# A change to a kernel

A Trainium2 kernel in raw Bass. Each change is traced through the code before it is run; then its result is given, and at the end why.

## The inputs

From the reference program:

~~~python
kernel_name = 'mk_xattn_ffn_d2_seqx_r4_6bf1f6'
~~~

The reference program's inputs, by name, type and shape:

~~~text
x: float32 [16, 128, 512]
ctx_2048: float32 [16, 128, 512]
L0_xattn_Wi: float32 [1536, 16]
L0_xattn_bi: float32 [16]
L0_xattn_Wf: float32 [1536, 16]
L0_xattn_bf: float32 [16]
L0_xattn_ln_scale: float32 [512]
L0_ffn_rms_weight: float32 [512]
L0_ffn_router_w: float32 [512, 8]
L0_ffn_w_gate: float32 [8, 512, 256]
L0_ffn_w_up: float32 [8, 512, 256]
L0_ffn_w_down: float32 [8, 256, 512]
L0_ffn_sw_gate: float32 [512, 256]
L0_ffn_sw_up: float32 [512, 256]
L0_ffn_sw_down: float32 [256, 512]
L1_xattn_q_w: float32 [512, 2048]
L1_xattn_q_b: float32 [2048]
L1_xattn_k_w: float32 [512, 2048]
L1_xattn_k_b: float32 [2048]
L1_xattn_v_w: float32 [512, 2048]
L1_xattn_v_b: float32 [2048]
L1_xattn_ki_w: float32 [512, 2048]
L1_xattn_ki_b: float32 [2048]
L1_xattn_vi_w: float32 [512, 2048]
L1_xattn_vi_b: float32 [2048]
L1_xattn_o_w: float32 [2048, 512]
L1_xattn_o_b: float32 [512]
L1_xattn_nq_s: float32 [2048]
L1_xattn_nkt_s: float32 [2048]
L1_xattn_nki_s: float32 [2048]
L1_ffn_weight: float32 [512, 512]
L1_ffn_bias: float32 [512]
~~~

## The kernel

This version passes the check below. Parts that the changes do not touch are left out, as marked.

~~~python
from contextlib import ExitStack
import numpy as np
import concourse.bass as bass
from concourse import mybir
F32 = mybir.dt.float32
F32R = mybir.dt.float32r
BF16 = mybir.dt.bfloat16
U32 = mybir.dt.uint32
ALU = mybir.AluOpType
ACT = mybir.ActivationFunctionType
AX = mybir.AxisListType.X
P = 128
B, S, D = 16, 128, 512
T = B * S
C = D // P
GB = 4
G = B // GB
N = GB * S
H0, DH0 = 16, 32
E, F = 8, 256
FC = F // P
TILES = 2 * T // P + E - 1
# ... lines 23 to 25 left out
FIRST = 1
class Own:
    def __init__(self, eng, sem):
        self.eng, self.sem, self.base, self.done, self.i, self.per = eng, sem, 0, 0, 0, 0
# ... lines 30 to 38 left out
class Phase:
# ... lines 40 to 49 left out
    def sb(self, name, shape, dt=F32):
        return self.stack.enter_context(self.nc.sbuf_tensor(f"{self.name}_{name}", shape, dt))
    def sem(self, name):
        self.sems.append(self.nc.alloc_semaphore(name=f"{self.name}_{name}"))
        return self.sems[-1]
    def hold(self, eng, sem):
        eng.sem_inc(sem, 1)
    def block(self):
        return self.stack.enter_context(self.nc.Block())
# ... lines 59 to 66 left out
        self.nc, self.K = nc, K
# ... lines 68 to 88 left out
        block = ph.block()
        @block.gpsimd
        def _(pool):
            nc.gpsimd.memset(K.ident[:], 0.0).then_inc(blank, 1)
            nc.gpsimd.memset(K.eps5[:], 1e-5)
            nc.gpsimd.memset(K.eps6[:], 1e-6)
            nc.gpsimd.memset(K.ones[:], 1.0).then_inc(blank, 1)
            pool.wait_ge(blank, 2)
            nc.gpsimd.affine_select(out=K.ident[:], in_=K.ident[:], compare_op=ALU.not_equal, fill=1.0,
                                    base=0, pattern=[[-1, P]], channel_multiplier=1).then_inc(made, 1)
            pool.wait_ge(made, 1)
# ... lines 100 to 103 left out
        sb, sem = ph.sb, ph.sem
# ... lines 105 to 108 left out
        bias = sb("bias", [64, 1])
# ... lines 110 to 119 left out
        loaded_w, loaded_ctx = sem("loaded_w"), sem("loaded_ctx")
        masks, own_dve, own_act, own_pool = sem("masks"), sem("own_dve"), sem("own_act"), sem("own_pool")
        wsum, xn_done = sem("wsum"), sem("xn_done")
        turned, xT_done, cT_done = sem("turned"), sem("xT_done"), sem("cT_done")
# ... lines 124 to 127 left out
        held_act = sem("held_act")
        block = ph.block()
        ps = K.ps
# ... lines 131 to 146 left out
        def _(pool):
            own = Own(pool, own_pool)
            nc.gpsimd.memset(w_gate[:], 0.0)
            nc.gpsimd.memset(bias[:], 0.0).then_inc(masks, 1)
            nc.gpsimd.memset(keep[:], 1.0)
            own(nc.gpsimd.memset(pen[:], 0.0))
            nc.gpsimd.memset(keep[:, :, 0:1], 0.0)
            nc.gpsimd.memset(pen[:, :, 0:1], -FAR).then_inc(masks, 1)
            pool.wait_ge(masks, 2)
# ... lines 156 to 163 left out
            def body(g, first):
                for c in range(C):
                    act.wait_ge(turned, FIRST + g * (2 * C) + c + 1)
                    ph.hold(act, held_act)
                    nc.scalar.activation(M.ctxT[:, c, bass.ds(g * N, N)], ps[:, c, :], ACT.Copy).then_inc(cT_done, 1)
                if not first:
                    softplus()
                    act.wait_ge(logf_done, g)
                act.wait_ge(fmin_done, g + 1)
                own(nc.scalar.activation(f_abs[32:64, :], ps[32:64, 6, :], ACT.Abs, bias=bias[32:64, :]))
# ... lines 174 to 214 left out
            def body(g, first):
                for c in range(C):
                    dve.wait_ge(turned, FIRST + g * (2 * C) + C + c + 1)
                    nc.vector.tensor_copy(M.xnT[:, c, bass.ds(g * N, N)], ps[:, 4 + c % 2, :]).then_inc(xT_done, 1)
                normalise(1 if first else within(nc, (g + 1) & (G - 1), G - 1))
                if not first:
                    decays(g - 1)
                dve.wait_ge(gates_done, g + 1)
                own(nc.vector.tensor_scalar(irow[:], ps[0:32, 6, :], bias[0:32, :], None, ALU.add))
                nc.vector.tensor_scalar(f_min[32:64, :], ps[32:64, 6, :], bias[32:64, :], 0.0, ALU.add, ALU.min
                                        ).then_inc(fmin_done, 1)
# ... lines 226 to 268 left out
def heads(nc, K, M, ctx_dram, ln_scale, blank_dram):
    PER = H0
    PAIRS = PER // 2
    RING = 4
    with Phase(nc, "heads") as ph:
        sb, sem = ph.sb, ph.sem
# ... lines 275 to 291 left out
        loaded_w, loaded_ctx, masks, pick_done = sem("loaded_w"), sem("loaded_ctx"), sem("masks"), sem("pick_done")
        own_dve, own_pool, ctx1_done, kT_done, qz_done = sem("own_dve"), sem("own_pool"), sem("ctx1_done"), sem("kT_done"), sem("qz_done")
        qk, gb, arg_done, dec_done, c_done, pv, h_done = (
            sem("qk"), sem("gb"), sem("arg_done"), sem("dec_done"), sem("c_done"), sem("pv"), sem("h_done"))
# ... lines 296 to 298 left out
        held_act, held_pool, held_pe, held_sp, held_dve = (
            sem("held_act"), sem("held_pool"), sem("held_pe"), sem("held_sp"), sem("held_dve"))
        def after(g, n):
            if n < PER:
                return g, n
            return ((g + 1) % G if isinstance(g, int) else within(nc, (g + 1) & (G - 1), G - 1)), n - PER
# ... lines 305 to 309 left out
        block = ph.block()
        ps = K.ps
# ... lines 312 to 333 left out
        def _(pool):
# ... lines 335 to 350 left out
            def values(g, count):
                pool.wait_ge(loaded_ctx, (count + 1) * 16)
                ph.hold(pool, held_pool)
                nc.gpsimd.tensor_copy(ctx1[:, bass.ds(half(g), 1), :, :, 0:DH0].rearrange("p a b h e -> p (a b h) e"),
                                      ctx[:].rearrange("p b (h e) -> p (b h) e", e=DH0)).then_inc(ctx1_done, 1)
            pool.wait_ge(loaded_w, 16)
            values(0, 0)
# ... lines 358 to 368 stand in the diff
                                        small[:, 5].unsqueeze(2).broadcast_to([P, GB * H0, DH0]),
                                        ALU.mult).then_inc(norm_done, 1)
                pool.wait_ge(norm_done, FIRST + g)
                ph.hold(pool, held_pool)
                out = sq[:].rearrange("p (b h) e -> p b (h e)", b=GB)
                own(nc.gpsimd.tensor_tensor(out, out, lnb[:].unsqueeze(1).broadcast_to([P, GB, D]), ALU.mult))
# ... lines 375 to 378 left out
        def _(act):
            act.wait_ge(masks, 1)
            act.wait_ge(qz_blank, 1)
            nc.scalar.activation(pick[:], ident2[:], ACT.Copy).then_inc(pick_done, 1)
            def keys(g, c):
                nc.scalar.activation(kT[:, c, :], M.ctxT[:, c, bass.ds(g * N, N)], ACT.Copy).then_inc(kT_done, 1)
            def query(g, h):
                c, j = divmod(h, 4)
                r = slice(32 * j, 32 * j + 32)
                nc.scalar.activation(qz[r, c % 2, j, :], M.xnT[r, c, bass.ds(g * N, N)], ACT.Copy).then_inc(qz_done, 1)
# ... lines 389 to 409 left out
            def square(g):
# ... lines 411 to 417 left out
            def body(g, first):
# ... lines 419 to 491 left out
            def body(g, first):
                for n in range(PER):
                    argument(g, n + 2)
                    decayed(g, n + 1, first)
                    if not first:
                        for at, step in ((2, divisor), (3, mean), (10, variance), (13, factor)):
                            if n == at:
                                step(g - 1)
# ... lines 500 to 537 left out
        def _(pe):
# ... lines 539 to 561 left out
            def outputs(g, n, first):
# ... lines 563 to 567 left out
                for b in range(GB):
                    at = (b * 2 + n % 2) * (DH0 + 1)
# ... lines 570 to 572 left out
                ins.then_inc(pv, 1)
            def body(g, first):
                for n in range(PER):
                    maxima(g, n + 2, first)
                    if n % 2 == 0:
                        scores(g, n + 2, first)
                    outputs(g, n, first)
# ... lines 580 to 585 left out
def mlstm(nc, K, ctx_dram, Wi, bi, Wf, bf, ln_scale, blank_dram):
    with Phase(nc, "mlstm") as ph:
        M = Gates()
        M.xcT = ph.sb("xcT", [P, 2, C, T])
        M.xnT, M.ctxT = M.xcT[:, 0], M.xcT[:, 1]
        M.nat = ph.sb("nat", [P, 2, G, GB, H0])
# ... lines 592 to 735 stand in the diff
        idx = sb("idx", [P, B, 8], U32)
        pos = sb("pos", [P, B, 2])
        row = sb("row", [P, B])
        chosen = sb("chosen", [P, 2, B, E])
        both = sb("both", [P, B, E])
        number = sb("number", [P, B, E])
        tile_number = sb("tile_number", [P, TILES + 1, E])
        tile_size = sb("tile_size", [P, E, B])
        before = sb("before", [P, P])
# ... lines 745 to 748 left out
        full = sb("full", [P, E, B])
        tiles = sb("tiles", [P, E])
        tiles_incl = sb("tiles_incl", [P, E])
        base = sb("base", [P, E])
        place = sb("place", [P, B, E])
        at = sb("at", [P, 2, B])
# ... lines 755 to 761 stand in the diff
        def _(pool):
            iota = lambda t, pattern: nc.gpsimd.iota(t[:], pattern=pattern, base=0, channel_multiplier=0,
                                                     allow_small_or_imprecise_dtypes=True)
            iota(number, [[0, B], [1, E]])
            iota(tile_number, [[1, TILES + 1], [0, E]])
            iota(tile_size, [[0, E], [P, B]])
            nc.gpsimd.memset(keep[:], 1.0).then_inc(blank, 1)
            nc.gpsimd.affine_select(out=before[:], in_=K.ones[:], compare_op=ALU.is_ge, fill=0.0, base=-1,
                                    pattern=[[1, P]], channel_multiplier=-1)
            pool.wait_ge(blank, 1)
            nc.gpsimd.memset(keep[:, :, 0:1], 0.0).then_inc(numbered, 1)
        @block.scalar
# ... lines 774 to 779 stand in the diff
            wide = lambda v: v.unsqueeze(2).broadcast_to([P, B, E])
            own(nc.vector.tensor_reduce(row[:], logits[:], AX, ALU.max))
            nc.vector.tensor_tensor(logits[:], logits[:], wide(row[:]), ALU.subtract).then_inc(shifted, 1)
            dve.wait_ge(exped, 1)
            own(nc.vector.tensor_reduce(row[:], logits[:], AX, ALU.add))
# ... lines 785 to 797 left out
            nc.vector.tensor_tensor(both[:], chosen[:, 0], chosen[:, 1], ALU.add).then_inc(both_done, 1)
# ... lines 799 to 825 left out
            own(nc.vector.tensor_copy(R.expert[:], whose[:]))
        @block.tensor
        def _(pe):
            pe.wait_ge(both_done, 1)
            pe.wait_ge(numbered, 1)
# ... lines 831 to 858 stand in the diff
                for j in range(2):
                    nc.gpsimd.indirect_dma_start(
                        out=rows_dram, out_offset=bass.IndirectOffsetOnAxis(ap=R.slot[:, j, b:b + 1], axis=0),
                        in_=normal[:, b, :], in_offset=None).then_inc(sorted_rows, 16)
            for b in range(B):
                scatter(b)
# ... lines 865 to 874 stand in the diff
                    if u:
                        act.wait_ge(hid_done, 2 * u + f - 1)
                    nc.scalar.activation(gated[:, f, :], ps[:, 2 * f, :], ACT.Silu).then_inc(silu_done, 1)
                for f in range(FC):
                    act.wait_ge(hid_done, 2 * u + f + 1)
                    if u >= 2:
                        act.wait_ge(down, 4 * (u - 1))
                    nc.scalar.activation(hl[:, u % 2, f, :], hid[:, f, :], ACT.Copy).then_inc(hl_done, 1)
        @block.vector
        def _(dve):
            def add(u):
                for b in range(GB):
                    dve.wait_ge(down, 4 * u + b + 1)
# ... lines 888 to 894 stand in the diff
            for u in range(G):
                for f in range(FC):
# ... lines 897 to 899 left out
                    nc.vector.tensor_tensor(hid[:, f, :], gated[:, f, :], ps[:, 2 * f + 1, :],
                                            ALU.mult).then_inc(hid_done, 1)
                for f in range(FC):
                    dve.wait_ge(hl_done, 2 * u + f + 1)
                    dve.wait_ge(hid_done, 2 * u + f + 1)
                    nc.vector.tensor_tensor(ht[:, u % 2, f, :], hid[:, f, :], hl[:, u % 2, f, :].bitcast(F32),
                                            ALU.subtract).then_inc(ht_done, 1)
# ... lines 907 to 910 left out
        def _(pe):
            def up(u):
                cols = slice(u * N, (u + 1) * N)
# ... lines 914 to 942 left out
def routed_experts(nc, K, R, rows_dram, y_dram, rms, weights):
    GU, DN = C * 2 * F, FC * D
    ACT_CUTS, DVE_CUTS, POOL_CUTS = 3, 3, 2
    with Phase(nc, "routed") as ph:
        sb, sem = ph.sb, ph.sem
        raw = sb("raw", [P, 4, GU + DN])
        wl = sb("wl", [P, 2, GU + DN], F32R)
        wt = sb("wt", [P, 2, GU + DN], F32R)
        h = sb("h", [P, 2, D])
        wcol = sb("wcol", [P, C])
        lead = sb("lead", [P, 2, C, P], F32R)
        trail = sb("trail", [P, 2, C, P], F32R)
# ... lines 955 to 959 left out
        raw_loaded = [sem(f"raw_loaded{k}") for k in range(4)]
# ... lines 961 to 963 left out
        col_loaded, wl_done, wt_done, turned, lead_done, trail_done = (
            sem("col_loaded"), sem("wl_done"), sem("wt_done"), sem("turned"), sem("lead_done"), sem("trail_done"))
        gu, silu_done, hid_done, hid_turned, hl_done, ht_done, down, y_done = (
            sem("gu"), sem("silu_done"), sem("hid_done"), sem("hid_turned"), sem("hl_done"), sem("ht_done"),
            sem("down"), sem("y_done"))
        own_lead, held_pool, held_act, held_sp = sem("own_lead"), sem("held_pool"), sem("held_act"), sem("held_sp")
        block = ph.block()
        ps = K.ps
# ... lines 972 to 1203 left out
def combine(nc, K, R, y_dram):
    RING = 4
    with Phase(nc, "combine") as ph:
# ... lines 1207 to 1210 left out
        block = ph.block()
        @block.scalar
        def _(act):
            row_stats.root(act)
        @block.gpsimd
        def _(pool):
            for b in range(B):
                if b >= RING:
                    pool.wait_ge(acc_done, b - RING + 1)
                for j in range(2):
                    nc.gpsimd.indirect_dma_start(
                        out=y[:, b % RING, j, :], out_offset=None, in_=y_dram,
                        in_offset=bass.IndirectOffsetOnAxis(ap=R.slot[:, j, b:b + 1], axis=0)
                    ).then_inc(fetched[b % RING], 16)
        @block.vector
        def _(dve):
            for b in range(B):
# ... lines 1228 to 1234 left out
                nc.vector.scalar_tensor_tensor(xb, y[:, b % RING, 1, :], R.weight[:, 1, b:b + 1], xb, ALU.mult, ALU.add
                                               ).then_inc(acc_done, 1)
                if b:
                    row_stats.batch(b - 1)
# ... lines 1239 to 1245 stand in the diff
        raw = sb("raw", [P, C, W2])
        wl = sb("wl", [P, 2, C, W2], F32R)
        wt = sb("wt", [P, 2, C, W2], F32R)
        bias = sb("bias", [P, H1])
        head = sb("head", [P, 2, T])
        sq = sb("sq", [P, 2, N])
        total = sb("total", [P, T])
        raw_loaded, bias_loaded, wl_done, wt_done = sem("raw_loaded"), sem("bias_loaded"), sem("wl_done"), sem("wt_done")
        product, head_done, sq_done, acc_done, held = sem("product"), sem("head_done"), sem("sq_done"), sem("acc_done"), sem("held")
        stored = [sem("stored0"), sem("stored1")]
        sums, std_done, own_dve, blank = sem("sums"), sem("std_done"), sem("own_dve"), sem("blank")
# ... lines 1257 to 1262 stand in the diff
            def load(pair):
                sp.dma_start(raw[:], w_dram[:, bass.ds(pair * W2, W2)].rearrange("(c p) n -> p c n", p=P)
                             ).then_inc(raw_loaded, 16)
            load(0)
            sp.dma_start(bias[:], b_dram.rearrange("(h p) -> p h", p=P), allow_slow_non_contiguous=True).then_inc(bias_loaded, 16)
            for tile, rows, by_element in ahead:
                sp.dma_start(tile, rows, allow_slow_non_contiguous=by_element).then_inc(ahead_loaded, 16)
            with sp.Fori(0, H1 // 4) as i:
                for p in range(2):
                    sp.wait_ge(wt_done, (i * 2 + p + 1) * 2)
                    ph.hold(sp, held_sp)
                    load(within(nc, (i * 2 + p + 1) & (H1 // 2 - 1), H1 // 2 - 1))
            sp.wait_ge(raw_loaded, 16 * (H1 // 2 + 1))
            if ahead:
                sp.wait_ge(ahead_loaded, 16 * len(ahead))
# ... lines 1278 to 1280 left out
        def _(pool):
            def cut(pair, p):
# ... lines 1283 to 1293 left out
        def _(act):
# ... lines 1295 to 1300 left out
            with act.Fori(0, H1 // 4) as i:
                for n in range(UN):
# ... lines 1303 to 1308 left out
                    nc.scalar.activation(head[:, hh % 2, g * N:(g + 1) * N], ps[:, n % 8, :], ACT.Identity,
                                         bias=b).then_inc(head_done, 1)
# ... lines 1311 to 1323 left out
        def _(dve):
            for first in (acc_done,):
                dve.sem_inc(first, FIRST)
            def cut(pair, p):
                for k in range(2):
                    dve.wait_ge(wl_done, pair * 2 + k + 1)
                    nc.vector.tensor_tensor(halves(k)(wt[:, p]), halves(k)(raw[:]), halves(k)(wl[:, p]).bitcast(F32),
                                            ALU.subtract).then_inc(wt_done, 1)
            cut(0, 0)
            dve.wait_ge(blank, 1)
            with dve.Fori(0, H1 // 4) as i:
                for n in range(UN):
# ... lines 1336 to 1340 left out
                    if n % 8 == 1:
                        p = n // 8
                        dve.wait_ge(product, FIRST + i * UN + 8 * p)
                        cut(i * 2 + p + 1, 1 - p)
            dve.wait_ge(std_done, 1)
            Own(dve, own_dve)(nc.vector.reciprocal(rstd[:], rstd[:]))
        @block.tensor
# ... lines 1348 to 1353 stand in the diff
                    p = hh // 2
                    if n % 8 == 0:
                        pe.wait_ge(wt_done, (i * 2 + p + 1) * 2)
                    pe.wait_ge(sq_done, FIRST + i * UN + max(n - 7, 0))
                    w = slice((hh % 2) * P, (hh % 2 + 1) * P)
                    cols = slice(g * N, (g + 1) * N)
# ... lines 1360 to 1368 left out
def values(nc, K, lead, trail, w_dram, v_dram):
    with Phase(nc, "values") as ph:
        sb, sem = ph.sb, ph.sem
        raw = sb("raw", [P, C, N])
        wl = sb("wl", [P, 2, C, N], F32R)
        wt = sb("wt", [P, 2, C, N], F32R)
        out = sb("out", [P, 2, 4, GB, DH1])
        raw_loaded, wl_done, wt_done, held = sem("raw_loaded"), sem("wl_done"), sem("wt_done"), sem("held")
# ... lines 1377 to 1379 left out
        block = ph.block()
        ps = K.ps
# ... lines 1382 to 1406 left out
        def _(pool):
            def cut(quad, p):
                pool.wait_ge(raw_loaded, (quad + 1) * 16)
                pool.sem_inc(held, 1)
                for c in range(C):
                    nc.gpsimd.tensor_scalar(wl[:, p, c, :], raw[:, c, :], 1.0, None, ALU.mult).then_inc(wl_done, 1)
            with pool.Fori(0, QUADS // 2) as i:
                for p in range(2):
                    pool.wait_ge(product, FIRST + i * 2 * B + B * p)
                    cut(i * 2 + p + 1, 1 - p)
# ... lines 1417 to 1477 left out
    A = Weights()
    A.raw = ph.sb("raw", [P, H1, D])
    A.kcol, A.qcol, A.vbias = (ph.sb(n, [P, H1]) for n in ("kcol", "qcol", "vbias"))
    A.obias = ph.sb("obias", [P, D])
    A.loads = [(A.raw[:], o_w.rearrange("(h p) d -> p h d", p=P), False),
               (A.obias[:], o_b.partition_broadcast(P), False)]
    A.loads += [(t[:], d.rearrange("(h p) -> p h", p=P), True) for t, d in ((A.kcol, nk), (A.qcol, nq), (A.vbias, v_b))]
    return A
def attend(nc, K, A, q_dram, k_dram, v_dram, rq, rk):
    QUADS = H1 // 4
    IT = G * QUADS
    with Phase(nc, "attend") as ph:
        sb, sem = ph.sb, ph.sem
# ... lines 1491 to 1510 left out
        own_dve, row_done, held_sp, held_act = sem("own_dve"), sem("row_done"), sem("held_sp"), sem("held_act")
# ... lines 1512 to 1524 left out
        block = ph.block()
        ps = K.ps
# ... lines 1527 to 1555 left out
        def _(pool):
            with pool.Fori(0, G) as g:
                xg = K.x[:, bass.ds(g * GB, GB), :]
                nc.gpsimd.tensor_tensor(xg, xg, obias[:].unsqueeze(1).broadcast_to([P, GB, D]), ALU.add
                                        ).then_inc(bias_done, 1)
# ... lines 1561 to 1588 left out
            def body(it, par, first, last):
                for j in range(4):
                    if j == 0 and not first:
                        head(it - 1, 1 - par, 2)
                        head(it - 1, 1 - par, 3)
                    if j >= 2:
                        head(it, par, j - 2)
                    if j < 3:
                        softmax(it, j + 1)
                    elif not last:
                        softmax(it + 1, 0)
                    turned(it, j)
# ... lines 1601 to 1688 left out
        def _(pe):
# ... lines 1690 to 1738 left out
            def body(it, par, first, last):
# ... lines 1740 to 1749 left out
                mix(it, 3)
            score(0, 0)
# ... lines 1752 to 1760 stand in the diff
        tern = sb("tern", [P, C, D])
        ternT = sb("ternT", [P, C, D], F32R)
        bias = sb("bias", [P, D])
        rows = sb("rows", [P, 1])
        scale = sb("scale", [P, 1])
        edge = sb("edge", [P, 2])
        loaded, abs_done, sums, own_dve, tern_done, turned, copied = (
            sem("loaded"), sem("abs_done"), sem("sums"), sem("own_dve"), sem("tern_done"), sem("turned"), sem("copied"))
# ... lines 1769 to 1774 stand in the diff
            sp.dma_start(bias[:], b_dram.partition_broadcast(P)).then_inc(loaded, 16)
            with sp.Fori(0, G) as g:
                sp.wait_ge(y_done, (g + 1) * GB)
                at = bass.ds(g * GB, GB)
                sp.dma_start(out[at].rearrange("b s d -> s b d"), K.x[:, at, :]).then_inc(stored, 16)
            sp.wait_ge(stored, 16 * G)
        @block.gpsimd
        def _(pool):
            pool.wait_ge(loaded, 32)
            with pool.Fori(0, G) as g:
                xg = K.x[:, bass.ds(g * GB, GB), :]
                nc.gpsimd.tensor_tensor(xg, xg, bias[:].unsqueeze(1).broadcast_to([P, GB, D]), ALU.add
                                        ).then_inc(bias_done, 1)
        @block.scalar
        def _(act):
            act.wait_ge(loaded, 32)
            nc.scalar.activation(size[:], w[:], ACT.Abs, accum_out=rows[:]).then_inc(abs_done, 1)
            for c in range(C):
                act.wait_ge(turned, c + 1)
                nc.scalar.activation(ternT[:, c, :], ps[:, c, :], ACT.Copy).then_inc(copied, 1)
        @block.vector
        def _(dve):
# ... lines 1797 to 1805 left out
            with dve.Fori(0, G) as g:
                dve.wait_ge(bias_done, g + 1)
                for b in range(GB):
                    dve.wait_ge(product, g * GB + b + 1)
                    xb = K.x[:, bass.ds(g * GB + b, 1), :].rearrange("p a d -> p (a d)")
                    nc.vector.scalar_tensor_tensor(xb, ps[:, b, :], scale[:, 0:1], xb, ALU.mult, ALU.add
# ... lines 1812 to 1817 stand in the diff
            for c in range(C):
                for o in range(C):
                    ins = nc.tensor.transpose(ps[:, c, o * P:(o + 1) * P], tern[:, o, c * P:(c + 1) * P], K.ident[:])
                ins.then_inc(turned, 1)
            pe.wait_ge(copied, C)
# ... lines 1823 to 1835 left out
def operands(ph):
    return ph.sb("lead", [P, C, T], F32R), ph.sb("trail", [P, C, T], F32R)
def two_layers(nc, a, out, upto=99):
    q_dram = nc.dram_tensor("q_heads", [H1, P, T], F32).ap()
    k_dram = nc.dram_tensor("k_heads", [H1, P, T], F32).ap()
    v_dram = nc.dram_tensor("v_heads", [H1, S, B, DH1], F32).ap()
    rows_dram = nc.dram_tensor("sorted_rows", [(TILES + 1) * P, D], F32).ap()
    y_dram = nc.dram_tensor("sorted_y", [TILES * P, D], F32).ap()
    with ExitStack() as stack:
        kept = lambda name, shape: stack.enter_context(nc.sbuf_tensor(name, shape, F32))
        K = Kept()
        K.x = kept("x_kept", [P, B, D])
        K.ident, K.ones = kept("ident", [P, P]), kept("ones", [P, P])
        K.eps5, K.eps6 = kept("eps5", [P, 1]), kept("eps6", [P, 1])
        K.scrap = kept("scrap", [P, 1])
        rq, rk = kept("rq", [P, B]), kept("rk", [P, B])
        K.ps = stack.enter_context(nc.psum_tensor("banks", [P, 8, 512], F32))
        R = Routing()
        R.weight = kept("weight", [P, 2, B])
        R.slot = stack.enter_context(nc.sbuf_tensor("slot", [P, 2, B], U32))
        R.expert = stack.enter_context(nc.sbuf_tensor("expert", [P, TILES + 1], U32))
        K.stats, K.mv, K.rstd = kept("stats", [P, B, 6]), kept("mv", [P, B, 2]), kept("rstd", [P, B])
        setup(nc, K)
# ... lines 1859 to 1866 stand in the diff
              a["L0_xattn_ln_scale"], rows_dram)
        if upto > 1:
# ... lines 1869 to 1879 stand in the diff
        if upto > 2:
            with Phase(nc, "of_attend") as outer:
                A = attend_weights(outer, a["L1_xattn_o_w"], a["L1_xattn_o_b"], a["L1_xattn_vi_b"],
# ... lines 1883 to 1896 stand in the diff
            block = ph.block()
            @block.sync
            def _(sp):
                sp.dma_start(out.rearrange("b s d -> s b d"), K.x[:]).then_inc(stored, 16)
                sp.wait_ge(stored, 16)
# ... lines 1902 to 1918 left out
~~~

## The check

Each version is built for the chip and then run in the instruction-level simulator with its race detector on. The run must end, and the outputs must be finite and agree with the reference within bounds. A version can fail by a data race, a semaphore race, a deadlock, NaN or inf, wrong values, a read of memory that it has not written, or a refusal by the build. The simulator fills memory that was never written with NaN and refuses most reads of bytes that still belong to an earlier tile.

## Change 1, to the kernel above

~~~diff
--- before.py
+++ after.py
@@ -358,11 +358,11 @@
             values(1, 1)
             with pool.Fori(1, G) as g:
                 own.enter(g - 1, 1)
-                pool.wait_ge(pv, g * PER)
-                values(after(g, PER)[0], g + 1)
                 pool.wait_ge(mean_done, g)
                 ph.hold(pool, held_pool)
                 shift(nc.gpsimd, g - 1)
+                pool.wait_ge(pv, g * PER)
+                values(after(g, PER)[0], g + 1)
                 pool.wait_ge(fac_done, g)
                 ph.hold(pool, held_pool)
                 nc.gpsimd.tensor_tensor(sq[:], raw_heads(g - 1)[:, :, 0:DH0],
@@ -592,144 +592,146 @@
         M.g = ph.sb("g", [64, T], F32R)
         gates(nc, K, M, ctx_dram, Wi, bi, Wf, bf)
         heads(nc, K, M, ctx_dram, ln_scale, blank_dram)
-def turn(nc, K, name, lead, trail, ctx_dram=None, rms=None, logits=None, router=None, normal=None):
-    with Phase(nc, name) as ph:
-        sb, sem = ph.sb, ph.sem
-        norm = ctx_dram is None
-        stage = sb("stage", [P, 2, GB, D])
-        mv, scale = K.mv, (K.rstd if rms is None else sb("scale", [P, B]))
-        square = sb("square", [P, B])
-        loaded = [sem("loaded0"), sem("loaded1")]
-        staged, turned, lead_done, trail_done = sem("staged"), sem("turned"), sem("lead_done"), sem("trail_done")
-        ms_done, rms_done = sem("ms_done"), sem("rms_done")
-        plain_done, logit_mm, logit_done = sem("plain_done"), sem("logit_mm"), sem("logit_done")
-        loaded_w, own_dve, held, held_act = sem("loaded_w"), sem("own_dve"), sem("held"), sem("held_act")
+def turn(nc, K, ph, block, stage, lead, trail, ctx_dram=None, rms=None, logits=None, router=None, normal=None):
+    sb, sem = ph.sb, ph.sem
+    norm = ctx_dram is None
+    mv, scale = K.mv, (K.rstd if rms is None else sb("scale", [P, B]))
+    square = sb("square", [P, B])
+    loaded = [sem("turn_loaded0"), sem("turn_loaded1")]
+    staged, turned, lead_done, trail_done = sem("turn_staged"), sem("turn_turned"), sem("turn_lead_done"), sem("turn_trail_done")
+    ms_done, rms_done = sem("turn_ms_done"), sem("turn_rms_done")
+    plain_done, logit_mm, logit_done = sem("turn_plain_done"), sem("turn_logit_mm"), sem("turn_logit_done")
+    loaded_w, own_dve, held, held_act = sem("turn_loaded_w"), sem("turn_own_dve"), sem("turn_held"), sem("turn_held_act")
+    if rms is not None:
+        copied = [sem("turn_copied0"), sem("turn_copied1")]
+        wcol = sb("wcol", [P, C])
+        rw = sb("rw", [P, C, E])
+        plain = sb("plain", [P, 2, C, N])
+    BANKS = 2 * C
+    ps = K.ps
+    @block.sync
+    def _(sp):
         if rms is not None:
-            copied = [sem("copied0"), sem("copied1")]
-            wcol = sb("wcol", [P, C])
-            rw = sb("rw", [P, C, E])
-            plain = sb("plain", [P, 2, C, N])
-        BANKS = 2 * C
-        block = ph.block()
-        ps = K.ps
-        @block.sync
-        def _(sp):
+            sp.dma_start(wcol[:], rms.rearrange("(c p) -> p c", p=P), allow_slow_non_contiguous=True).then_inc(loaded_w, 16)
+            sp.dma_start(rw[:], router.rearrange("(c p) e -> p c e", p=P)).then_inc(loaded_w, 16)
+            with sp.Fori(0, G // 2) as i:
+                for q in range(2):
+                    sp.wait_ge(staged, i * 2 + q + 1)
+                    sp.dma_start(normal[:, bass.ds((i * 2 + q) * GB, GB), :], stage[:, q]).then_inc(copied[q], 16)
+            for q in range(2):
+                sp.wait_ge(copied[q], FIRST + G // 2 * 16)
+        if not norm:
+            for q in range(2):
+                sp.dma_start(stage[:, q], ctx_dram[q * GB:(q + 1) * GB].rearrange("b s d -> s b d")
+                             ).then_inc(loaded[q], 16)
+            for q in range(2):
+                sp.wait_ge(turned, (q + 1) * C)
+                sp.dma_start(stage[:, q], ctx_dram[(2 + q) * GB:(3 + q) * GB].rearrange("b s d -> s b d")
+                             ).then_inc(loaded[q], 16)
+    @block.vector
+    def _(dve):
+        dve.sem_inc(trail_done, BANKS)
+        for first in () if rms is None else copied:
+            dve.sem_inc(first, FIRST)
+        own = Own(dve, own_dve)
+        if rms is not None:
+            own(nc.vector.tensor_tensor(square[:], mv[:, :, 1], K.rstd[:], ALU.mult))
+            nc.vector.tensor_tensor(square[:], square[:], K.rstd[:], ALU.mult).then_inc(ms_done, 1)
+            dve.wait_ge(rms_done, 1)
+            own(nc.vector.reciprocal(square[:], square[:]))
+            own(nc.vector.tensor_tensor(scale[:], K.rstd[:], square[:], ALU.mult))
+        if rms is not None:
+            dve.wait_ge(loaded_w, 32)
+        def stage_rows(i, q):
             if rms is not None:
-                sp.dma_start(wcol[:], rms.rearrange("(c p) -> p c", p=P), allow_slow_non_contiguous=True).then_inc(loaded_w, 16)
-                sp.dma_start(rw[:], router.rearrange("(c p) e -> p c e", p=P)).then_inc(loaded_w, 16)
-                with sp.Fori(0, G // 2) as i:
-                    for q in range(2):
-                        sp.wait_ge(staged, i * 2 + q + 1)
-                        sp.dma_start(normal[:, bass.ds((i * 2 + q) * GB, GB), :], stage[:, q]).then_inc(copied[q], 16)
+                dve.wait_ge(copied[q], FIRST + i * 16)
+            if not (isinstance(i, int) and i == 0):
+                dve.wait_ge(turned, (i - 1) * (2 * C) + (q + 1) * C)
+            for b in range(GB):
+                g4 = (i * 2 + q) * GB + b
+                ins = nc.vector.tensor_scalar(
+                    stage[:, q, b, :], K.x[:, bass.ds(g4, 1), :].rearrange("p a d -> p (a d)"),
+                    mv[:, bass.ds(g4, 1), 0:1].rearrange("p a d -> p (a d)"), scale[:, bass.ds(g4, 1)],
+                    ALU.subtract, ALU.mult)
+            ins.then_inc(staged, 1)
+        def body(i, more):
+            for q in range(2):
+                cols = bass.ds((i * 2 + q) * N, N)
+                for c in range(C):
+                    dve.wait_ge(lead_done, i * (2 * C) + q * C + c + 1)
+                    src = ps[:, c + 4 * q, :] if rms is None else plain[:, q, c, :]
+                    nc.vector.tensor_tensor(trail[:, c, cols], src, lead[:, c, cols].bitcast(F32),
+                                            ALU.subtract).then_inc(trail_done, 1)
+                if norm and more:
+                    stage_rows(i + 1, q)
+        if norm:
+            stage_rows(0, 0)
+            stage_rows(0, 1)
+        with dve.Fori(0, G // 2 - 1) as i:
+            body(i, True)
+        body(G // 2 - 1, False)
+    @block.scalar
+    def _(act):
+        act.sem_inc(logit_done, 2)
+        if rms is not None:
+            act.wait_ge(ms_done, 1)
+            nc.scalar.activation(square[:], square[:], ACT.Sqrt, bias=K.eps6[:, 0:1]).then_inc(rms_done, 1)
+            act.wait_ge(loaded_w, 32)
+        with act.Fori(0, G // 2) as i:
+            for q in range(2):
+                cols = bass.ds((i * 2 + q) * N, N)
+                for c in range(C):
+                    act.wait_ge(turned, i * (2 * C) + q * C + c + 1)
+                    if rms is None:
+                        ph.hold(act, held_act)
+                        nc.scalar.activation(lead[:, c, cols], ps[:, c + 4 * q, :], ACT.Copy).then_inc(lead_done, 1)
+                    else:
+                        act.wait_ge(logit_mm, i * 2 + q + 1)
+                        act.wait_ge(trail_done, i * BANKS + q * C + c + 1)
+                        nc.scalar.activation(plain[:, q, c, :], ps[:, c + 4 * q, :], ACT.Identity,
+                                             scale=wcol[:, c:c + 1]).then_inc(plain_done, 1)
+                        act.wait_ge(plain_done, i * (2 * C) + q * C + c + 1)
+                        ph.hold(act, held_act)
+                        nc.scalar.activation(lead[:, c, cols], plain[:, q, c, :], ACT.Copy).then_inc(lead_done, 1)
+            if rms is not None:
                 for q in range(2):
-                    sp.wait_ge(copied[q], FIRST + G // 2 * 16)
-            if not norm:
+                    act.wait_ge(logit_mm, 2 + i * 2 + q + 1)
+                    ph.hold(act, held_act)
+                    nc.scalar.activation(logits[:, bass.ds((i * 2 + q) * GB, GB), :],
+                                         ps[:, 4 * q, 0:GB * E].rearrange("p (b e) -> p b e", b=GB),
+                                         ACT.Identity).then_inc(logit_done, 1)
+    @block.tensor
+    def _(pe):
+        pe.sem_inc(logit_mm, 2)
+        with pe.Fori(0, G // 2) as i:
+            for q in range(2):
+                if norm:
+                    pe.wait_ge(staged, i * 2 + q + 1)
+                else:
+                    pe.wait_ge(loaded[q], i * 16 + 16)
+                if rms is not None:
+                    pe.wait_ge(logit_done, i * 2 + q + 1)
+                for c in range(C):
+                    pe.wait_ge(trail_done, i * BANKS + q * C + c + 1)
+                    for b in range(GB):
+                        ins = nc.tensor.transpose(ps[:, c + 4 * q, b * S:(b + 1) * S],
+                                                  stage[:, q, b, c * P:(c + 1) * P], K.ident[:])
+                    ins.then_inc(turned, 1)
+            if rms is not None:
                 for q in range(2):
-                    sp.dma_start(stage[:, q], ctx_dram[q * GB:(q + 1) * GB].rearrange("b s d -> s b d")
-                                 ).then_inc(loaded[q], 16)
-                for q in range(2):
-                    sp.wait_ge(turned, (q + 1) * C)
-                    sp.dma_start(stage[:, q], ctx_dram[(2 + q) * GB:(3 + q) * GB].rearrange("b s d -> s b d")
-                                 ).then_inc(loaded[q], 16)
-        @block.vector
-        def _(dve):
-            dve.sem_inc(trail_done, BANKS)
-            for first in () if rms is None else copied:
-                dve.sem_inc(first, FIRST)
-            own = Own(dve, own_dve)
-            if rms is not None:
-                own(nc.vector.tensor_tensor(square[:], mv[:, :, 1], K.rstd[:], ALU.mult))
-                nc.vector.tensor_tensor(square[:], square[:], K.rstd[:], ALU.mult).then_inc(ms_done, 1)
-                dve.wait_ge(rms_done, 1)
-                own(nc.vector.reciprocal(square[:], square[:]))
-                own(nc.vector.tensor_tensor(scale[:], K.rstd[:], square[:], ALU.mult))
-            if rms is not None:
-                dve.wait_ge(loaded_w, 32)
-            def stage_rows(i, q):
-                if rms is not None:
-                    dve.wait_ge(copied[q], FIRST + i * 16)
-                if not (isinstance(i, int) and i == 0):
-                    dve.wait_ge(turned, (i - 1) * (2 * C) + (q + 1) * C)
-                for b in range(GB):
-                    g4 = (i * 2 + q) * GB + b
-                    ins = nc.vector.tensor_scalar(
-                        stage[:, q, b, :], K.x[:, bass.ds(g4, 1), :].rearrange("p a d -> p (a d)"),
-                        mv[:, bass.ds(g4, 1), 0:1].rearrange("p a d -> p (a d)"), scale[:, bass.ds(g4, 1)],
-                        ALU.subtract, ALU.mult)
-                ins.then_inc(staged, 1)
-            def body(i, more):
-                for q in range(2):
-                    cols = bass.ds((i * 2 + q) * N, N)
-                    for c in range(C):
-                        dve.wait_ge(lead_done, i * (2 * C) + q * C + c + 1)
-                        src = ps[:, c + 4 * q, :] if rms is None else plain[:, q, c, :]
-                        nc.vector.tensor_tensor(trail[:, c, cols], src, lead[:, c, cols].bitcast(F32),
-                                                ALU.subtract).then_inc(trail_done, 1)
-                    if norm and more:
-                        stage_rows(i + 1, q)
-            if norm:
-                stage_rows(0, 0)
-                stage_rows(0, 1)
-            with dve.Fori(0, G // 2 - 1) as i:
-                body(i, True)
-            body(G // 2 - 1, False)
-        @block.scalar
-        def _(act):
-            act.sem_inc(logit_done, 2)
-            if rms is not None:
-                act.wait_ge(ms_done, 1)
-                nc.scalar.activation(square[:], square[:], ACT.Sqrt, bias=K.eps6[:, 0:1]).then_inc(rms_done, 1)
-                act.wait_ge(loaded_w, 32)
-            with act.Fori(0, G // 2) as i:
-                for q in range(2):
-                    cols = bass.ds((i * 2 + q) * N, N)
-                    for c in range(C):
-                        act.wait_ge(turned, i * (2 * C) + q * C + c + 1)
-                        if rms is None:
-                            ph.hold(act, held_act)
-                            nc.scalar.activation(lead[:, c, cols], ps[:, c + 4 * q, :], ACT.Copy).then_inc(lead_done, 1)
-                        else:
-                            act.wait_ge(logit_mm, i * 2 + q + 1)
-                            act.wait_ge(trail_done, i * BANKS + q * C + c + 1)
-                            nc.scalar.activation(plain[:, q, c, :], ps[:, c + 4 * q, :], ACT.Identity,
-                                                 scale=wcol[:, c:c + 1]).then_inc(plain_done, 1)
-                            act.wait_ge(plain_done, i * (2 * C) + q * C + c + 1)
-                            ph.hold(act, held_act)
-                            nc.scalar.activation(lead[:, c, cols], plain[:, q, c, :], ACT.Copy).then_inc(lead_done, 1)
-                if rms is not None:
-                    for q in range(2):
-                        act.wait_ge(logit_mm, 2 + i * 2 + q + 1)
-                        ph.hold(act, held_act)
-                        nc.scalar.activation(logits[:, bass.ds((i * 2 + q) * GB, GB), :],
-                                             ps[:, 4 * q, 0:GB * E].rearrange("p (b e) -> p b e", b=GB),
-                                             ACT.Identity).then_inc(logit_done, 1)
-        @block.tensor
-        def _(pe):
-            pe.sem_inc(logit_mm, 2)
-            with pe.Fori(0, G // 2) as i:
-                for q in range(2):
-                    if norm:
-                        pe.wait_ge(staged, i * 2 + q + 1)
-                    else:
-                        pe.wait_ge(loaded[q], i * 16 + 16)
-                    if rms is not None:
-                        pe.wait_ge(logit_done, i * 2 + q + 1)
-                    for c in range(C):
-                        pe.wait_ge(trail_done, i * BANKS + q * C + c + 1)
-                        for b in range(GB):
-                            ins = nc.tensor.transpose(ps[:, c + 4 * q, b * S:(b + 1) * S],
-                                                      stage[:, q, b, c * P:(c + 1) * P], K.ident[:])
-                        ins.then_inc(turned, 1)
-                if rms is not None:
-                    for q in range(2):
-                        pe.wait_ge(plain_done, i * (2 * C) + (q + 1) * C)
-                        pe.wait_ge(loaded_w, 32)
-                        for b in range(GB):
-                            for c in range(C):
-                                ins = nc.tensor.matmul(ps[:, 4 * q, b * E:(b + 1) * E], plain[:, q, c, b * S:(b + 1) * S],
-                                                       rw[:, c, :], start=(c == 0), stop=(c == C - 1))
-                        ins.then_inc(logit_mm, 1)
-def choose(nc, K, R, logits):
+                    pe.wait_ge(plain_done, i * (2 * C) + (q + 1) * C)
+                    pe.wait_ge(loaded_w, 32)
+                    for b in range(GB):
+                        for c in range(C):
+                            ins = nc.tensor.matmul(ps[:, 4 * q, b * E:(b + 1) * E], plain[:, q, c, b * S:(b + 1) * S],
+                                                   rw[:, c, :], start=(c == 0), stop=(c == C - 1))
+                    ins.then_inc(logit_mm, 1)
+    def all_turned(eng):
+        eng.wait_ge(trail_done, BANKS + G * C)
+        if rms is not None:
+            eng.wait_ge(logit_done, 2 + G)
+    return all_turned
+def choose(nc, K, R, logits, raw, wl):
     with Phase(nc, "choose") as ph:
         sb, sem = ph.sb, ph.sem
         top = sb("top", [P, B, 8])
@@ -755,7 +757,7 @@
         passed = sb("passed", [P, TILES + 1, E])
         whose = sb("whose", [P, TILES + 1])
         own_dve, shifted, exped, numbered, blank = sem("own_dve"), sem("shifted"), sem("exped"), sem("numbered"), sem("blank")
-        both_done, counted = sem("both_done"), sem("counted")
+        both_done, counted, cut = sem("both_done"), sem("counted"), sem("cut")
         block = ph.block()
         ps = K.ps
         @block.gpsimd
@@ -774,6 +776,8 @@
         def _(act):
             act.wait_ge(shifted, 1)
             nc.scalar.activation(logits[:], logits[:], ACT.Exp).then_inc(exped, 1)
+            nc.scalar.activation(wl[:], raw[:], ACT.Copy).then_inc(cut, 1)
+            act.wait_ge(cut, 1)
         @block.vector
         def _(dve):
             own = Own(dve, own_dve)
@@ -831,28 +835,30 @@
             flat = both[:].rearrange("p b e -> p (b e)")
             nc.tensor.matmul(ps[:, 0, 0:B * E], before[:], flat, start=True, stop=True)
             nc.tensor.matmul(ps[:, 1, 0:B * E], K.ones[:], flat, start=True, stop=True).then_inc(counted, 1)
-def shared_expert(nc, K, R, lead, trail, normal, rows_dram, weights):
-    CH = (2 * C * F + FC * D) // 512
+SHARED = 2 * C * F + FC * D
+def shared_weights(nc, ph, block, raw, weights):
+    loaded = ph.sem("shared_loaded")
+    @block.sync
+    def _(sp):
+        for w, at, n in zip(weights, (0, C * F, 2 * C * F), (C * F, C * F, FC * D)):
+            sp.dma_start(raw[:, at:at + n].rearrange("p (c f) -> p c f", f=w.shape[-1]),
+                         w.rearrange("(c p) f -> p c f", p=P)).then_inc(loaded, 16)
+        sp.wait_ge(loaded, 48)
+def shared_expert(nc, K, R, lead, trail, normal, rows_dram, raw, wl):
+    CH = SHARED // 512
     UP, DOWN = C * F, 2 * C * F
     with Phase(nc, "shared") as ph:
         sb, sem = ph.sb, ph.sem
-        raw = sb("raw", [P, CH * 512])
-        wl = sb("wl", [P, CH * 512], F32R)
         wt = sb("wt", [P, CH * 512], F32R)
         gated = sb("gated", [P, FC, N])
         hid = sb("hid", [P, FC, N])
         hl = sb("hl", [P, 2, FC, N], F32R)
         ht = sb("ht", [P, 2, FC, N], F32R)
-        raw_loaded, wl_done, wt_done, sorted_rows = sem("raw_loaded"), sem("wl_done"), sem("wt_done"), sem("sorted_rows")
+        wt_done, sorted_rows = sem("wt_done"), sem("sorted_rows")
         gu, silu_done, hid_done, hl_done, ht_done = sem("gu"), sem("silu_done"), sem("hid_done"), sem("hl_done"), sem("ht_done")
         down, acc_done = sem("down"), sem("acc_done")
         block = ph.block()
         ps = K.ps
-        @block.sync
-        def _(sp):
-            for w, at, n in zip(weights, (0, UP, DOWN), (UP, UP, FC * D)):
-                sp.dma_start(raw[:, at:at + n].rearrange("p (c f) -> p c f", f=w.shape[-1]),
-                             w.rearrange("(c p) f -> p c f", p=P)).then_inc(raw_loaded, 16)
         @block.gpsimd
         def _(pool):
             def scatter(b):
@@ -865,10 +871,6 @@
             pool.wait_ge(sorted_rows, 16 * 2 * B)
         @block.scalar
         def _(act):
-            act.wait_ge(raw_loaded, 48)
-            for k in range(CH):
-                cols = slice(k * 512, (k + 1) * 512)
-                nc.scalar.activation(wl[:, cols], raw[:, cols], ACT.Copy).then_inc(wl_done, 1)
             for u in range(G):
                 for f in range(FC):
                     act.wait_ge(gu, 2 * u + f + 1)
@@ -888,7 +890,6 @@
                     xb = K.x[:, u * GB + b, :]
                     nc.vector.tensor_tensor(xb, xb, ps[:, 4 + b, :], ALU.add).then_inc(acc_done, 1)
             for k in range(CH):
-                dve.wait_ge(wl_done, k + 1)
                 cols = slice(k * 512, (k + 1) * 512)
                 nc.vector.tensor_tensor(wt[:, cols], raw[:, cols], wl[:, cols].bitcast(F32), ALU.subtract
                                         ).then_inc(wt_done, 1)
@@ -1239,7 +1240,7 @@
             dve.wait_ge(acc_done, B)
             row_stats.batch(B - 1)
             row_stats.deviations(dve)
-def project(nc, K, name, lead, trail, w_dram, b_dram, out_dram, rstd, ahead=()):
+def project(nc, K, name, lead, trail, ctx_dram, w_dram, b_dram, out_dram, rstd, ahead=()):
     W2 = 2 * P
     with Phase(nc, name) as ph:
         sb, sem = ph.sb, ph.sem
@@ -1257,6 +1258,7 @@
         held_act, held_sp, ahead_loaded = sem("held_act"), sem("held_sp"), sem("ahead_loaded")
         block = ph.block()
         ps = K.ps
+        all_turned = turn(nc, K, ph, block, head[:].rearrange("p q (b d) -> p q b d", b=GB), lead, trail, ctx_dram)
         UN = 4 * G
         @block.sync
         def _(sp):
@@ -1348,6 +1350,7 @@
         def _(pe):
             for first in (product,):
                 pe.sem_inc(first, FIRST)
+            all_turned(pe)
             with pe.Fori(0, H1 // 4) as i:
                 for n in range(UN):
                     hh, g = divmod(n, G)
@@ -1752,9 +1755,11 @@
             blocks(pe, body)
             for b in range(GB):
                 output(IT - 1, 1, b)
-def ternary(nc, K, lead, trail, w_dram, b_dram, out):
+def ternary(nc, K, w_dram, b_dram, out):
     with Phase(nc, "ternary") as ph:
         sb, sem = ph.sb, ph.sem
+        lead, trail = operands(ph)
+        stage = sb("stage", [P, 2, GB, D])
         w = sb("w", [P, C, D])
         size = sb("size", [P, C, D])
         low = sb("low", [P, C, D])
@@ -1769,6 +1774,7 @@
         bias_done, product, y_done, stored = sem("bias_done"), sem("product"), sem("y_done"), sem("stored")
         block = ph.block()
         ps = K.ps
+        all_turned = turn(nc, K, ph, block, stage, lead, trail)
         @block.sync
         def _(sp):
             sp.dma_start(w[:], w_dram.rearrange("(c p) i -> p c i", p=P)).then_inc(loaded, 16)
@@ -1812,6 +1818,7 @@
                                                    ).then_inc(y_done, 1)
         @block.tensor
         def _(pe):
+            all_turned(pe)
             pe.wait_ge(abs_done, 1)
             nc.tensor.matmul(ps[:, 4, 0:1], K.ones[:], rows[:], start=True, stop=True).then_inc(sums, 1)
             pe.wait_ge(tern_done, 1)
@@ -1859,8 +1866,7 @@
         if upto > 1:
             with Phase(nc, "of_ctx") as ph:
                 lead, trail = operands(ph)
-                turn(nc, K, "turn_ctx", lead, trail, ctx_dram=a["ctx_2048"])
-                project(nc, K, "keys", lead, trail, a["L1_xattn_ki_w"], a["L1_xattn_ki_b"], k_dram, rk,
+                project(nc, K, "keys", lead, trail, a["ctx_2048"], a["L1_xattn_ki_w"], a["L1_xattn_ki_b"], k_dram, rk,
                         [(K.x[:], a["x"].rearrange("b s d -> s b d"), False)])
                 values(nc, K, lead, trail, a["L1_xattn_vi_w"], v_dram)
         mlstm(nc, K, a["ctx_2048"], a["L0_xattn_Wi"], a["L0_xattn_bi"], a["L0_xattn_Wf"], a["L0_xattn_bf"],
@@ -1869,11 +1875,14 @@
             with Phase(nc, "of_x1") as ph:
                 lead, trail = operands(ph)
                 normal, logits = ph.sb("normal", [P, B, D]), ph.sb("logits", [P, B, E])
-                turn(nc, K, "turn_x1", lead, trail, rms=a["L0_ffn_rms_weight"], logits=logits,
-                     router=a["L0_ffn_router_w"], normal=normal)
-                choose(nc, K, R, logits)
-                shared_expert(nc, K, R, lead, trail, normal, rows_dram,
-                              [a[f"L0_ffn_sw_{n}"] for n in ("gate", "up", "down")])
+                raw, wl = ph.sb("raw", [P, SHARED]), ph.sb("wl", [P, SHARED], F32R)
+                with Phase(nc, "turn_x1") as sub:
+                    block = sub.block()
+                    shared_weights(nc, sub, block, raw, [a[f"L0_ffn_sw_{n}"] for n in ("gate", "up", "down")])
+                    turn(nc, K, sub, block, sub.sb("stage", [P, 2, GB, D]), lead, trail, rms=a["L0_ffn_rms_weight"],
+                         logits=logits, router=a["L0_ffn_router_w"], normal=normal)
+                choose(nc, K, R, logits, raw, wl)
+                shared_expert(nc, K, R, lead, trail, normal, rows_dram, raw, wl)
             routed_experts(nc, K, R, rows_dram, y_dram, a["L0_ffn_rms_weight"],
                            [a[f"L0_ffn_w_{n}"] for n in ("gate", "up", "down")])
             combine(nc, K, R, y_dram)
@@ -1883,14 +1892,10 @@
                                    a["L1_xattn_nq_s"], a["L1_xattn_nki_s"])
                 with Phase(nc, "of_x2") as ph:
                     lead, trail = operands(ph)
-                    turn(nc, K, "turn_x2", lead, trail)
-                    project(nc, K, "queries", lead, trail, a["L1_xattn_q_w"], a["L1_xattn_q_b"], q_dram, rq, A.loads)
+                    project(nc, K, "queries", lead, trail, None, a["L1_xattn_q_w"], a["L1_xattn_q_b"], q_dram, rq, A.loads)
                 attend(nc, K, A, q_dram, k_dram, v_dram, rq, rk)
         if upto > 3:
-            with Phase(nc, "of_x3") as ph:
-                lead, trail = operands(ph)
-                turn(nc, K, "turn_x3", lead, trail)
-                ternary(nc, K, lead, trail, a["L1_ffn_weight"], a["L1_ffn_bias"], out)
+            ternary(nc, K, a["L1_ffn_weight"], a["L1_ffn_bias"], out)
             return
         with Phase(nc, "store") as ph:
             stored = ph.sem("stored")
~~~

### Trace

1. Diff, in order.
 - `heads`, pool loop: the `mean_done` wait and `shift(nc.gpsimd, g - 1)` move ahead of the `pv` wait and `values(...)`, which writes `ctx1`.
 - `turn`: becomes a helper inside a caller's phase and block. It takes `stage` as an argument, prefixes its semaphores `turn_`, and returns `all_turned`.
 - `choose`: takes `raw` and `wl`. The scalar engine copies `raw` into `wl` after the Exp, with new semaphore `cut`.
 - `shared_weights`: new, three loads into `raw`, waited at 48. `shared_expert` loses its loads, its `wl` loop, and the waits on `raw_loaded` and `wl_done`.
 - `project`: calls `turn` in its own block with `head` as the stage. The tensor engine calls `all_turned(pe)`.
 - `ternary`: allocates `lead`, `trail` and `stage`, calls `turn` in its own block, and the tensor engine calls `all_turned(pe)`.
 - `two_layers`: the separate turn phases go, and `of_x1` gains `raw` and `wl`.

2. `heads`. Can the pool now hang? At g=1 it waits `mean_done` ≥ 1, and only then `pv` ≥ 16. The mean of group 0 is issued by the vector engine in body 1 at `if n == at`, n=3. Body 1 uses the half of `ctx1` filled by `values(1, 1)`, before the loop. At a middle trip, g=2, body 2 uses the half that trip g=1 filled. So the mean that trip g awaits needs no values that trip g has yet to write. The `pv` wait still stands directly before `values`, so overwriting a half is still guarded. `shift` keeps its `mean_done` wait. The left-out step bodies cannot be checked, but the printed order gives no cycle.

3. `turn` counts. G=4, C=4, BANKS=8. The vector engine adds 8 to `trail_done` at its start, then one increment per (i, q, c), 16 in all, ending at 24. `all_turned` waits `BANKS + G * C` = 24, so every subtraction, and the scalar reads before it through `lead_done`, has finished. The transposes at i=0, q=0, c=0 need 1, met by the initial 8; at i=1, q=1, c=3 they need 8+4+4=16, available from the eight trails of i=0. These are the old counts.

4. `project`, stage aliasing. `head` is [128, 2, 2048] F32, and the rearrange with b=4 gives [128, 2, 4, 512], the stage's shape. Could the result write overwrite staged rows before their transposition? `head` is written by the scalar engine from products, which follow the tensor engine's `all_turned(pe)`. Trail 24 follows lead 16, which follows the last transpose. Project's first product into any of the eight banks also comes after all turning reads. Both concerns end at that wait.

5. `project`, K.x. In "keys" the `ahead` list loads `K.x`. There `ctx_dram` is given, so `norm` is false and `stage_rows` is never called: the vector engine does not read `K.x`. In "queries" `ahead` is `A.loads`, which targets `A.raw`, `A.obias` and the columns, not `K.x`. On the sync queue turn's second pair of loads waits `turned` ≥ 4 and 8, which the tensor engine reaches from `loaded[q]` alone, so `load(0)` behind it is not part of a cycle.

6. `choose` and `shared_expert`. Who fills `raw` before the copy? `shared_weights` issues three DMAs at 16 each, and the sync queue waits 48 inside the "turn_x1" block, which closes before `choose`. The copy waits on itself with `act.wait_ge(cut, 1)` before that block's end. SHARED = 2·4·256 + 2·512 = 3072 columns, the same bytes as `CH * 512`. In `shared_expert` the vector engine's `wt` subtraction reads `wl` one phase later, replacing the removed `wl_done`. The Exp on `logits` is untouched and `exped` still follows it.

7. Space in `of_x1`, KiB per partition: `K.x` 32, `lead`+`trail` 64, `normal` 32, `raw`+`wl` 24, then `stage` 16 and `plain` 16: 184 plus about 3 of small tensors. With `shared_expert`: 152 + 12 + 4 + 4 + 8 + 8 = 188 plus the small ones. The Trainium skill's SBUF page gives about 208 usable, so this fits with a wide margin.

8. `ternary`. With `ctx_dram` None and `rms` None, `norm` is true and the vector engine now runs `stage_rows` within this block. It reads `K.x[:, bass.ds(g4, 1), :]` for batches 0–3, 4–7, then 8–11 and 12–15 after `turned` reaches 4 and 8. Who else touches `K.x` here? The pool, among others:
 `pool.wait_ge(loaded, 32)`
 `nc.gpsimd.tensor_tensor(xg, xg, bias[:]..., ALU.add)` with `xg = K.x[:, bass.ds(g * GB, GB), :]`.
 `loaded` counts the DMAs of `w` and `bias`, which the sync queue issues at once: turn's sync body is empty in this case.

9. Is there any edge from the staging to the pool's add? `turn` defines bodies for sync, vector, scalar and tensor; none for gpsimd. `all_turned` is called only on `pe`. The pool's loop waits on nothing later than `loaded`. For g=0 the add writes batches 0–3 while `stage_rows(0, 0)` may read them. For g=2 it writes batches 8–11, which `stage_rows(1, 0)` reads only after the first transposes and subtractions, so the pool can easily get there first. Before the change, "turn_x3" was its own phase and its end separated the two; that separation is gone. The architecture page of the Trainium skill says engines run in parallel and meet only through semaphores, and none joins these.

10. The rest of `ternary`. The vector engine's output add into `K.x` waits `bias_done` and `product`, and follows staging. The tensor engine's products follow `all_turned`, so banks 0–7 are free. The scalar Abs follows turn's scalar work in program order and touches `w`, `size` and `rows` only.

11. Weighing. Steps 2 to 7 leave no fault on the printed lines. Step 9 is an unordered read and write of `K.x` between vector and pool, present on every schedule as a missing edge, even if the values happened to survive. Wrong outputs (a bias normalised into the rows) would be the secondary effect. The forecast is a data race in `ternary`.

Verdict before the run: it fails with a data race (chance of passing: 4 in 100).

### Result

The version failed with a data race.

~~~text
RaceCondition: Single-core race (core 0)
WRITE(x_kept) without proper synchronization with prior op READ(x_kept) which is DVE instruction #1623, but this WRITE is only synchronized with DVE instructions through #1622.
Prior Instruction I-10609 : DVE TensorScalarPtr out=[dt.float32@ternary_stage_set:[[4096, 128], [1, 512]]] in=[dt.float32@x_kept_set:[[8192, 128], [1, 512]], dt.float32@mv_set:[[32, 128], [1, 1]], dt.float32@rstd_set:[[16, 128], [1, 1]]] op0=AluOpType.subtract reverse0=False op1=AluOpType.mult reverse1=False apply_transpose=False is_tensor_scalar_addr=False is_scalar_tensor_tensor=False is_tensor_tensor_scan=False negate_second_output=False 
Current Instruction I-10884 :  PL TensorTensor out=[dt.float32@x_kept_set:R[Pool_tmp_10891][[8192, 128], [1, 2048]]] in=[dt.float32@x_kept_set:R[Pool_tmp_10891][[8192, 128], [1, 2048]], dt.float32@ternary_bias_set:[[512, 128], [0, 4], [1, 512]]] op=AluOpType.add  update:S[ternary_bias_done]++1
~~~

## Trying a fix

Step 9 names this fault. The prior READ, DVE instruction #1623, is the `tensor_scalar` in `stage_rows` that writes `ternary_stage`; the unsynchronised WRITE is the pool's add with `ternary_bias`, known to be ordered only through DVE #1622. The pool needs the `all_turned` wait before its loop.

~~~diff
--- before.py
+++ after.py
@@ -1788,4 +1788,5 @@
         def _(pool):
             pool.wait_ge(loaded, 32)
+            all_turned(pool)
             with pool.Fori(0, G) as g:
                 xg = K.x[:, bass.ds(g * GB, GB), :]
~~~

Trail count 24 is reached only after all four `stage_rows` calls on the vector engine, so every staging read of `K.x` precedes the pool's first add. Turning needs nothing from the pool, and the vector engine's `bias_done` wait stands after it, so no cycle forms. No semaphore or memory is added. The remaining risk is a second race in `ternary` behind this one, or in left-out lines; the printed waits show none. Chance of passing: 92 in 100.

The patched version passed the check.

The run confirms that the missing order was the only fault the check found; the patched version was not run on a chip. The patch cures it. The eight subtractions of the last trip are waited for too, where `staged` ≥ 4 would do, so the bias add no longer overlaps any of the turning. The change's other hunks passed together and are not proven singly.

## Why change 1 failed

A helper's reads in a caller's block must be ordered against another engine's write to the same bytes. The rule comes from the message and from the Trainium skill's architecture page: engines run independently and are ordered only by semaphores. Before the change the separate "turn_x3" phase ended before ternary began. A chip would be exposed too: rows could be staged with the bias already added. Not run there.

The trace in hindsight. Steps 8 and 9 decided it.

Two phrases are false. Step 1 says that in `two_layers` "the separate turn phases go"; those of "turn_ctx", "turn_x2" and "turn_x3" go, but "turn_x1" stays a phase of its own, opened by `with Phase(nc, "turn_x1") as sub:`, as step 6 has it. Step 5 says the tensor engine reaches `turned` 4 and 8 "from `loaded[q]` alone"; it also waits `trail_done` at 1 to 8, met by the initial `BANKS` = 8, so its conclusion holds.

The counts of steps 3 and 7 recount correctly: 24, 16, 184 and 188 KiB.

Step 9's claim that the old phase's end separated the two rests on left-out `Phase` lines; the message's order through #1622 fits it. Step 2 rests partly on left-out step bodies.

To carry over. When a helper that had its own phase is merged into its caller's block, list every engine in that block that writes what the helper reads, or that reads or writes what the helper writes, and in PSUM every engine that reads or writes a bank and quadrant that another engine of the helper reads or writes. Find for each what orders it against the helper's accesses to the same bytes, or in PSUM against another engine's accesses to the same bank and quadrant; where those accesses are one engine's compute, a wait on the last of them is enough, and the helper's whole completion is not always needed. Here the pool wrote `K.x` in place without any such order.
